# A change to a kernel

A Trainium2 kernel in raw Bass. Each change is traced through the code before it is run; then its result is given, and at the end why.

## The inputs

The reference program's inputs, by name, type and shape:

~~~text
x: float32 [16, 128, 128]
ctx_1024: float32 [16, 128, 128]
L0_attn_gamma1: float32 [128]
L0_attn_beta1: float32 [128]
L0_attn_wq: float32 [128, 16, 8]
L0_attn_wk: float32 [128, 16, 8]
L0_attn_wv: float32 [128, 16, 8]
L0_attn_wo: float32 [16, 8, 128]
L0_attn_w1: float32 [128, 512]
L0_attn_b1: float32 [512]
L0_attn_w2: float32 [512, 128]
L0_attn_b2: float32 [128]
L0_xattn_q_w: float32 [128, 128]
L0_xattn_q_b: float32 [128]
L0_xattn_kv_w: float32 [256, 128]
L0_xattn_kv_b: float32 [256]
L0_xattn_qn_w: float32 [8]
L0_xattn_qn_b: float32 [8]
L0_xattn_kn_w: float32 [8]
L0_xattn_kn_b: float32 [8]
L0_xattn_out_w: float32 [128, 128]
L0_xattn_out_b: float32 [128]
L0_ffn_W1: float32 [8, 128, 512]
L0_ffn_b1: float32 [8, 512]
L0_ffn_W2: float32 [8, 512, 128]
L0_ffn_b2: float32 [8, 128]
~~~

## The kernel

This version passes the check below. Parts that the changes do not touch are left out, as marked.

~~~python
from contextlib import ExitStack
import numpy as np
import concourse.bass as bass
from concourse import mybir
F32 = mybir.dt.float32
BF16 = mybir.dt.bfloat16
I32 = mybir.dt.int32
U32 = mybir.dt.uint32
ALU = mybir.AluOpType
ACT = mybir.ActivationFunctionType
AX = mybir.AxisListType
P = 128
B = 16
H = 16
HD = 8
GB = 4
G = B // GB
W = GB * P
NTOK = B * P
NF = 4
NE = 8
SLOTS = B + NE - 1
ROW = P + 4
STAB = 0.001
LN_EXP = "natural_log_exp_and_others"
NO_TOKEN = 65536.0
TERMS_K = (0, 0, 0, 1, 1, 2)
TERMS_Q = (0, 1, 2, 0, 1, 0)
KROWS = HD * len(TERMS_K)
AHEAD = 3
RING = 4
HALF = 64
CONSTS = ("ident", "center", "mean8", "same_head", "rotate", "cos", "sin", "lower", "ones", "row0")
def constants():
    i = np.arange(P)
    same = (i[:, None] // HD == i[None, :] // HD).astype(np.float32)
    d = i % 64 // 8
    feature = 16 * (i % 8) + 8 * (i // 64) + d
    permute = (i[:, None] == feature[None, :]).astype(np.float32)
    freq = 1.0 / 10000.0 ** (np.arange(0, HD, 2, dtype=np.float32) / HD)
    ang = np.arange(P, dtype=np.float32)[None, :] * freq[d // 2][:, None]
    scale = HD ** -0.5
    rot = np.zeros((P, P), np.float32)
    rot[i[1::2], i[0::2]] = -1.0
    rot[i[0::2], i[1::2]] = 1.0
    row0 = np.zeros((P, P), np.float32)
    row0[0] = 1.0
    mats = {
        "ident": np.eye(P), "center": (np.eye(P) - same / HD) @ permute,
        "mean8": permute.T @ (same / HD) @ permute, "same_head": same, "rotate": permute.T @ rot @ permute, "cos": np.cos(ang) * scale, "sin": np.sin(ang) * scale,
        "lower": (i[:, None] < i[None, :]), "ones": np.ones((P, P)), "row0": row0,
    }
    small = np.zeros((P, 64), np.float32)
    small[:, 0:H] = i[:, None] // HD == np.arange(H)[None, :]
    small[:, 16:16 + NE] = np.arange(NE)[None, :]
    small[:, 32:48] = i[:, None] + P * np.arange(B)[None, :]
    return np.ascontiguousarray(np.concatenate([mats[n].astype(np.float32) for n in CONSTS] + [small], 1))
def decoder_layer(nc, x, ctx_in, attn_w, w1, w2, col_params, row_params, xw, eW1, eb1, eW2, eb2, consts, ones_row,
                  out):
    packed_scr = [nc.dram_tensor(f"{n}_packed_scratch", (2, len(TERMS_K), P // 2, NTOK), BF16).ap() for n in "kq"]
    sorted_scr = nc.dram_tensor("sorted_scratch", (SLOTS * P, ROW), F32).ap()
    out_rows = out.rearrange("b s e -> (b s) e")
    with ExitStack() as ctx:
        def sb(name, shape, dt=F32):
            return ctx.enter_context(nc.sbuf_tensor(name, shape, dt))
        def sem(name):
            return ctx.enter_context(nc.semaphore(name))
        X = sb("X", [P, NTOK])
        N = sb("N", [P, NTOK])
        LNT = sb("LNT", [P, NTOK])
        QP = sb("QP", [P, NTOK])
        KP = sb("KP", [P, NTOK])
        V = sb("V", [P, NTOK])
        ADD = sb("ADD", [P, NTOK])
        CTX = sb("CTX", [P, NTOK])
        KVS = sb("KVS", [P, B, P + H + 4])
        PART = sb("PART", [P, 2, 3, W], BF16)
        QPK = sb("QPK", [P, H // 2, NTOK], BF16)
        KPK = sb("KPK", [P, H // 2, NTOK], BF16)
        EW1 = sb("EW1", [P, NE, NF * P])
        EW2 = sb("EW2", [P, NE, NF, P])
        VAUG = sb("VAUG", [P, B, H, HD + 1])
        EXPS = CTX[:, :].rearrange("p (r w) -> p r w", r=4)
        qpk_f = QPK[:, :, :].rearrange("p i t -> p (i t)").bitcast(F32)
        kpk_f = KPK[:, :, :].rearrange("p i t -> p (i t)").bitcast(F32)
        HT = qpk_f[:, 0:4096].rearrange("p (r c w) -> p r c w", r=2, c=NF)
        CTXT = qpk_f[:, 4096:6144]
        X2 = KVS[:, :, 0:ROW]
        XS = kpk_f[:, 0:SLOTS * ROW].rearrange("p (s r) -> p s r", s=SLOTS)
        XST = qpk_f[:, 0:SLOTS * P]
        HE = kpk_f[:, SLOTS * ROW:SLOTS * ROW + 2 * NF * P].rearrange("p (c t) -> p c t", c=2 * NF)
        C = sb("C", [P, len(CONSTS) * P + 64])
        K = {n: C[:, i * P:(i + 1) * P] for i, n in enumerate(CONSTS)}
        head_mask = C[:, len(CONSTS) * P:len(CONSTS) * P + H]
        expert_no = C[:, len(CONSTS) * P + 16:len(CONSTS) * P + 16 + NE]
        token_no = C[:, len(CONSTS) * P + 32:len(CONSTS) * P + 48]
        WA = sb("WA", [P, 4, P])
        WQ, WK, WV, WO = (WA[:, n, :] for n in range(4))
        W1 = sb("W1", [P, NF * P])
        W2 = sb("W2", [P, NF, P])
        XW = sb("XW", [P, 4, P])
        XWT = sb("XWT", [P, 4, P])
        cols = sb("cols", [P, 18])
        GAMMA, BETA, QB, KB, QNW, QNB, KNW, KNB = (cols[:, i:i + 1] for i in range(8))
        QBC, KBC = cols[:, 16:17], cols[:, 17:18]
# ... lines 106 to 111 left out
        mv = sb("mv", [P, 4, B, 2])
        lnv = sb("lnv", [P, 4, B])
        rstd = sb("rstd", [P, 4, B])
        RD = sb("RD", [P, B, H])
        M = sb("M", [P, RING, H])
        NEGM = sb("NEGM", [H, RING, P], BF16)
# ... lines 118 to 120 left out
        OH = V[:, 0:P].rearrange("p (b e) -> p b e", e=NE)
# ... lines 122 to 127 left out
        XBS = ADD[:, 0:P]
        RES = ADD[:, P:3 * P].rearrange("p (a e) -> p a e", a=2)
        OUTN = ADD[:, 3 * P:4 * P]
# ... lines 131 to 134 left out
        ps = ctx.enter_context(nc.psum_tensor("ps", [P, 8, W], F32))
        def cs(g):
            return slice(g * W, (g + 1) * W)
        def blk(t, b):
            return t[:, b * P:(b + 1) * P]
        def rows_of(t, g):
            return t[:, cs(g)].rearrange("p (b e) -> p b e", b=GB)
        def bank_rows(bank):
            return ps[:, bank, :].rearrange("p (b e) -> p b e", b=GB)
# ... lines 144 to 168 left out
        s_x1b = sem("s_x1b")
# ... lines 170 to 177 left out
        s_aff = [sem("s_aff_k"), sem("s_aff_q")]
        s_hi = [sem("s_hi_k"), sem("s_hi_q")]
        s_r1 = [sem("s_r1_k"), sem("s_r1_q")]
        s_mid = [sem("s_mid_k"), sem("s_mid_q")]
        s_lo = [sem("s_lo_k"), sem("s_lo_q")]
        s_scr = [sem("s_scr_k"), sem("s_scr_q")]
        s_pack = [[sem(f"s_pack_k{g}") for g in range(G)], [sem(f"s_pack_q{g}") for g in range(G)]]
        s_qc = sem("s_qc"); s_rot = sem("s_rot"); s_t1 = sem("s_t1"); s_t2 = sem("s_t2"); s_qh = sem("s_qh")
        s_sm = sem("s_sm"); s_max = sem("s_max")
        s_mT = sem("s_mT"); s_negm = sem("s_negm")
        s_mrow = [sem(f"s_mrow{n}") for n in range(RING)]
        s_sc = sem("s_sc"); s_exp = sem("s_exp"); s_pv = sem("s_pv")
        s_rd2 = sem("s_rd2"); s_on = sem("s_on")
        s_oT = sem("s_oT"); s_oTs = sem("s_oTs"); s_pr = sem("s_pr"); s_y2 = sem("s_y2"); s_x2 = sem("s_x2")
        s_x2id = sem("s_x2id")
        s_rt = sem("s_rt")
        s_oh = sem("s_oh"); s_rank = sem("s_rank")
        s_pos = sem("s_pos"); s_cnt = sem("s_cnt")
        s_fillm = sem("s_fillm"); s_sort = sem("s_sort"); s_xs = sem("s_xs")
        s_xsT = sem("s_xsT"); s_xst = sem("s_xst")
        s_eb2 = sem("s_eb2")
        s_h = sem("s_h"); s_ha = sem("s_ha"); s_hb = sem("s_hb"); s_ye = sem("s_ye")
        s_xb = sem("s_xb"); s_res = sem("s_res"); s_est = sem("s_est"); s_emv = sem("s_emv")
        s_elv = sem("s_elv"); s_ers = sem("s_ers"); s_outn = sem("s_outn")
        s_tokf = sem("s_tokf"); s_tok = sem("s_tok"); s_out = sem("s_out")
        block = ctx.enter_context(nc.Block())
        @block.sync
        def _(sp):
            xv = x.rearrange("b s e -> s b e")
            for g in range(G):
                sp.dma_start(rows_of(X, g), xv[:, g * GB:(g + 1) * GB, :]).then_inc(ld_x[g], 16)
            sp.dma_start(C[:, :], consts).then_inc(ld_const, 16)
            sp.dma_start(cols[:, 0:12], col_params).then_inc(ld_small, 16)
            sp.dma_start(WA[:, :, :], attn_w.rearrange("n e f -> e n f")).then_inc(ld_attn, 16)
            sp.dma_start(W1[:, :], w1).then_inc(ld_ffn, 16)
            sp.dma_start(W2[:, :, :], w2.rearrange("(c p) e -> p c e", p=P)).then_inc(ld_ffn, 16)
            sp.dma_start(rows[:, :, :], row_params[None, :, :].to_broadcast([P, 3, P])).then_inc(ld_rows, 16)
            sp.dma_start(CTX[:, :].rearrange("p (b e) -> p b e", b=B), ctx_in.rearrange("b s e -> s b e")).then_inc(ld_ctx, 16)
            sp.dma_start(XW[:, :, :], xw.rearrange("n o i -> o n i")).then_inc(ld_xw, 16)
            sp.dma_start(EB1[:, :, :], eb1).then_inc(ld_exp, 16)
            sp.dma_start(EW1[:, :, :], eW1.rearrange("e d f -> d e f")).then_inc(ld_exp, 16)
            sp.dma_start(EW2[:, :, :, :], eW2.rearrange("e (c p) d -> p e c d", p=P)).then_inc(ld_exp, 16)
            for r in (KROWS, HALF + KROWS):
                sp.dma_start(KPK[r:r + 1, :, :], ones_row).then_inc(ld_ones, 16)
            for t, (pack, terms) in enumerate(((KPK, TERMS_K), (QPK, TERMS_Q))):
                scr = packed_scr[t]
                for g in range(G):
                    for n in range(3):
                        sp.wait_ge((s_hi, s_mid, s_lo)[n][t], g + 1)
                        for m in [m for m, part in enumerate(terms) if part == n]:
                            sp.dma_start(scr[:, m, :, cs(g)], PART[:, g % 2, n, :]).then_inc(s_scr[t], 16)
                    sp.wait_ge(s_scr[t], 16 * len(terms) * (g + 1))
                    if t == 1 and g == 0:
                        sp.wait_ge(s_kc, G)
                        sp.wait_ge(s_v2, G)
                        sp.wait_ge(s_f2, G)
                    for r in range(2):
                        sp.dma_start(pack[HALF * r:HALF * r + KROWS, :, cs(g)],
                                     scr[r].rearrange("m (d i) s -> (m d) i s", d=HD)[:, :, cs(g)]).then_inc(s_pack[t][g], 16)
            sp.wait_ge(s_qc, G)
            sp.dma_start(EB2, eb2[None, :, :].to_broadcast([P, NE, P])).then_inc(ld_eb2, 16)
            for b in range(B):
                sp.wait_ge(s_negm, b + 1)
                sp.dma_start(QPK[KROWS:HALF + KROWS + 1:HALF, :, b * P:(b + 1) * P],
                             NEGM[:, b % RING, :]).then_inc(s_mrow[b % RING], 16)
            sp.wait_ge(s_sort, 16 * B)
            sp.wait_ge(s_sc, 4 * B)
            sp.dma_start(XS, sorted_scr.rearrange("(s p) r -> p s r", p=P)).then_inc(s_xs, 16)
        @block.tensor
        def _(pe):
            mm = nc.tensor.matmul
            def transposes(bank, src, g, done, k=GB):
                for j in range(k):
                    last = nc.tensor.transpose(ps[:, bank, j * P:(j + 1) * P], blk(src, g * GB + j), K["ident"])
                last.then_inc(done, 1)
            pe.wait_ge(ld_const, 16)
            def norm_T(n):
                for g in range(G):
                    pe.wait_ge(s_norm[n], g + 1)
                    if g >= 2:
                        pe.wait_ge(s_lnT[n], g - 1)
                    transposes(g % 2, N, g, s_nT[n])
# ... lines 260 to 315 left out
            def ffn1(g):
                pe.wait_ge(s_lnT[1], g + 1)
                for c in range(NF):
                    if g >= 1:
                        pe.wait_ge(s_g1, NF * (g - 1) + c + 1)
                    mm(ps[:, 4 + c, :], W1[:, c * P:(c + 1) * P], LNT[:, cs(g)], start=True, stop=True).then_inc(s_f1, 1)
            def ffn2(g):
                pe.wait_ge(s_g1, NF * (g + 1))
                if g == 0:
                    pe.wait_ge(s_add, G)
                if g >= 2:
                    pe.wait_ge(s_g2, g - 1)
                for j in range(GB):
                    o = ps[:, 2 + g % 2, j * P:(j + 1) * P]
                    for c in range(NF):
                        mm(o, HT[:, g % 2, c, j * P:(j + 1) * P], W2[:, c, :], start=(c == 0), stop=False)
                    last = mm(o, K["row0"], rows[:, 0, :], start=False, stop=True)
                last.then_inc(s_f2, 1)
# ... lines 334 to 354 left out
            for g in range(G):
# ... lines 356 to 361 left out
                if g == 0:
                    pe.wait_ge(s_xwt, 2)
                mm(ps[:, 2 + g % 2, :], XWT[:, 1, :], CTXT[:, cs(g)], start=True, stop=True).then_inc(s_kc, 1)
                if g == 0:
                    pe.wait_ge(s_g1, NF * G)
# ... lines 367 to 372 left out
                if g >= 2:
                    pe.wait_ge(s_lv[0], g - 1)
                mm(ps[:, 6 + g % 2, :], K["mean8"], QP[:, cs(g)], start=True, stop=True).then_inc(s_var[0], 1)
            pe.wait_ge(s_cTs, G)
            norm_T(2)
            for g in range(G):
# ... lines 379 to 381 left out
                if g >= 2:
                    pe.wait_ge(s_n8[1], g - 1)
                mm(ps[:, 2 + g % 2, :], XWT[:, 0, :], LNT[:, cs(g)], start=True, stop=True).then_inc(s_qc, 1)
                pe.wait_ge(s_sq[1], g + 1)
                if g == 0:
                    pe.wait_ge(s_lv[0], G)
                if g >= 2:
                    pe.wait_ge(s_lv[1], g - 1)
                mm(ps[:, 6 + g % 2, :], K["mean8"], QP[:, cs(g)], start=True, stop=True).then_inc(s_var[1], 1)
            for g in range(G):
                pe.wait_ge(s_aff[1], g + 1)
                if g == 0:
                    pe.wait_ge(s_vaug, G)
                if g >= 2:
                    pe.wait_ge(s_t2, g - 1)
                mm(ps[:, 4 + g % 2, :], K["rotate"], V[:, cs(g)], start=True, stop=True).then_inc(s_rot, 1)
            def unit(u):
                b, r = divmod(u, 4)
                return b, r % 2, r // 2
            def scores_for_max(u):
                b, par, half = unit(u)
                if u % (4 * GB) == 0:
                    pe.wait_ge(s_pack[0][b // GB], 32)
                    pe.wait_ge(s_pack[1][b // GB], 32)
                if u == 0:
                    pe.wait_ge(s_lnT[2], G)
                if u >= 2:
                    pe.wait_ge(s_max, u - 1)
                t = slice(b * P, (b + 1) * P)
                for j in range(4):
                    last = mm(ps[:, u % 2, j * P:(j + 1) * P], QPK[HALF * par:HALF * par + KROWS, 4 * half + j, t],
                              KPK[HALF * par:HALF * par + KROWS, 4 * half + j, t], start=True, stop=True)
                last.then_inc(s_sm, 1)
            def max_T(b):
                pe.wait_ge(s_max, 4 * (b + 1))
                if b == 0:
                    pe.wait_ge(s_lv[1], G)
                if b >= 1:
                    pe.wait_ge(s_negm, b)
                nc.tensor.transpose(ps[0:H, 7, 0:P], M[:, b % RING, :], K["ident"]).then_inc(s_mT, 1)
            def scores(u):
                b, par, half = unit(u)
                if u % 4 == 0:
                    pe.wait_ge(s_mrow[b % RING], 16 * (b // RING + 1))
                if u == 0:
                    pe.wait_ge(ld_ones, 32)
                    pe.wait_ge(s_n8[1], G)
                    pe.wait_ge(s_t2, G)
                if u >= 3:
                    pe.wait_ge(s_exp, u - 2)
                t = slice(b * P, (b + 1) * P)
                for j in range(4):
                    last = mm(ps[:, 2 + u % 3, j * P:(j + 1) * P], KPK[HALF * par:HALF * par + KROWS + 1, 4 * half + j, t],
                              QPK[HALF * par:HALF * par + KROWS + 1, 4 * half + j, t], start=True, stop=True)
                last.then_inc(s_sc, 1)
            def times_v(u):
                b, par, half = unit(u)
                pe.wait_ge(s_exp, u + 1)
                if u % 4 == 0 and b >= 2:
                    pe.wait_ge(s_on, b - 1)
                if u == 0:
                    pe.wait_ge(s_vaug, G)
                for j in range(4):
                    h = 2 * (4 * half + j) + par
                    last = mm(ps[:, 5 + b % 2, h * 9:h * 9 + 9], EXPS[:, u % 4, j * P:(j + 1) * P], VAUG[:, b, h, :],
                              start=True, stop=True)
                last.then_inc(s_pv, 1)
            for b in range(AHEAD):
                for r in range(4):
                    scores_for_max(4 * b + r)
                max_T(b)
            for u in range(4 * B):
                b, r = divmod(u, 4)
                scores(u)
                if b + AHEAD < B:
                    scores_for_max(u + 4 * AHEAD)
                if u >= 2:
                    times_v(u - 2)
                if r == 0 and 1 <= b and b + AHEAD - 1 < B:
                    max_T(b + AHEAD - 1)
            times_v(4 * B - 2)
            times_v(4 * B - 1)
            for g in range(G):
                pe.wait_ge(s_on, GB * (g + 1))
                if g == 0:
                    pe.wait_ge(s_max, 4 * B)
                    pe.wait_ge(s_exp, 4 * B)
                if g >= 2:
                    pe.wait_ge(s_oTs, g - 1)
                transposes(g % 2, KP, g, s_oT)
            for g in range(G):
                pe.wait_ge(s_oTs, g + 1)
                if g >= 2:
                    pe.wait_ge(s_y2, g - 1)
                for j in range(GB):
                    last = mm(ps[:, 2 + g % 2, j * P:(j + 1) * P], blk(QP, g * GB + j), XWT[:, 3, :], start=True, stop=True)
                last.then_inc(s_pr, 1)
            pe.wait_ge(s_oh, 1)
            pe.wait_ge(s_negm, B)
            oh = OH[:, :, :].rearrange("p b e -> p (b e)")
            mm(ps[:, 7, 0:P], K["lower"], oh, start=True, stop=True)
            mm(ps[:, 7, P:2 * P], K["ones"], oh, start=True, stop=True).then_inc(s_rank, 1)
            pe.wait_ge(s_xs, 16)
            pe.wait_ge(s_oTs, G)
            for n in range((SLOTS + 3) // 4):
                if n >= 2:
                    pe.wait_ge(s_xst, n - 1)
                k = min(4, SLOTS - 4 * n)
                for j in range(k):
                    last = nc.tensor.transpose(ps[:, n % 2, j * P:(j + 1) * P], XS[:, 4 * n + j, 0:P], K["ident"])
                last.then_inc(s_xsT, 1)
            pe.wait_ge(s_xst, (SLOTS + 3) // 4)
            pe.wait_ge(s_y2, G)
            pe.sem_inc(s_ye, 1)
            pe.wait_ge(ld_exp, 16 * 3)
            reg = [pe.value_load(cnti[0:1, 1, h:h + 1], min_val=0, max_val=SLOTS) for h in range(NE + 1)]
            for h in range(NE):
                with pe.Fori(reg[h], reg[h + 1]) as t:
                    pe.wait_ge(s_hb, t + 1)
                    pe.wait_ge(s_ha, t + 1)
                    for c in range(2 * NF):
                        e = (h + c // NF) % NE
                        last = mm(ps[:, c // NF, (c % NF) * P:(c % NF + 1) * P], EW1[:, e, (c % NF) * P:(c % NF + 1) * P],
                                  XST[:, bass.ds(t * P, P)], start=True, stop=True)
                    last.then_inc(s_h, 1)
# ... lines 507 to 514 left out
        def _(act):
            A = nc.scalar.activation
            def inv_std(n, g, eps):
                act.wait_ge(s_mv[n], g + 1)
                b = slice(g * GB, (g + 1) * GB)
                A(lnv[:, n, b], mv[:, n, b, 1], ACT.Ln, bias=eps).then_inc(s_lnv[n], 1)
                act.wait_ge(s_lnv[n], g + 1)
                A(rstd[:, n, b], lnv[:, n, b], ACT.Exp, scale=-0.5).then_inc(s_rstd[n], 1)
            nc.scalar.preload_act_table_set(LN_EXP)
            for g in range(G):
                inv_std(0, g, 1e-6)
            def affine_T(n):
                for g in range(G):
                    act.wait_ge(s_nT[n], g + 1)
                    A(LNT[:, cs(g)], ps[:, g % 2, :], ACT.Identity, bias=BETA, scale=GAMMA).then_inc(s_lnT[n], 1)
            act.wait_ge(ld_small, 16)
            affine_T(0)
            for g in range(G):
                act.wait_ge(s_kv, 2 * g + 2)
                nc.scalar.copy(V[:, cs(g)], ps[:, 5 + 2 * (g % 2), :]).then_inc(s_v, 1)
            for g in range(G):
                act.wait_ge(s_attT, g + 1)
                nc.scalar.copy(QP[:, cs(g)], ps[:, g % 2, :]).then_inc(s_attTs, 1)
            for g in range(G):
                inv_std(1, g, 1e-6)
            affine_T(1)
            for g in range(G + 1):
                if g < G:
                    for c in range(NF):
                        act.wait_ge(s_f1, NF * g + c + 1)
                        if g >= 2 and c == 0:
                            act.wait_ge(s_f2, g - 1)
                        A(HT[:, g % 2, c, :], ps[:, 4 + c, :], ACT.Gelu, bias=B1C[:, c:c + 1]).then_inc(s_g1, 1)
                if g >= 1:
                    act.wait_ge(s_f2, g)
                    A(LNT[:, cs(g - 1)], ps[:, 2 + (g - 1) % 2, :], ACT.Gelu).then_inc(s_g2, 1)
            act.wait_ge(s_prep, 1)
            nc.scalar.copy(XWT[:, :, :].rearrange("p n e -> p (n e)"), ps[:, 7, :]).then_inc(s_xwt, 1)
            nc.scalar.copy(cols[:, 16:18], ps[:, 6, 0:2]).then_inc(s_xwt, 1)
            nc.scalar.preload_act_table_set(LN_EXP)
            for g in range(G):
                act.wait_ge(s_cT, g + 1)
                nc.scalar.copy(CTXT[:, cs(g)], ps[:, g % 2, :]).then_inc(s_cTs, 1)
            def square(t, g, done_mm, bias):
                act.wait_ge(done_mm, g + 1)
                if t == 1:
                    act.wait_ge(s_lo[0], g + 1)
                A(QP[:, cs(g)], ps[:, 2 + g % 2, :], ACT.Square, bias=bias).then_inc(s_sq[t], 1)
            def head_inv_std(t, g):
                act.wait_ge(s_var[t], g + 1)
                A(KP[:, cs(g)], ps[:, 6 + g % 2, :], ACT.Ln, bias=1e-6).then_inc(s_lv[t], 1)
                act.wait_ge(s_lv[t], g + 1)
                A(KP[:, cs(g)], KP[:, cs(g)], ACT.Exp, scale=-0.5).then_inc(s_rs[t], 1)
            def parts(t, g, src, rest):
                act.wait_ge((s_aff[0], s_qh)[t], g + 1)
                if g >= 2:
                    act.wait_ge(s_scr[t], 16 * len(TERMS_K) * (g - 1))
                if t == 1 and g < 2:
                    act.wait_ge(s_scr[0], 16 * len(TERMS_K) * G)
                nc.scalar.copy(PART[:, g % 2, 0, :], src[:, cs(g)]).then_inc(s_hi[t], 1)
                act.wait_ge(s_r1[t], g + 1)
                nc.scalar.copy(PART[:, g % 2, 1, :], rest[:, cs(g)]).then_inc(s_mid[t], 1)
            for g in range(G + 1):
                if g < G:
# ... lines 579 to 584 left out
            for g in range(G):
                act.wait_ge(s_nT[2], g + 1)
                nc.scalar.copy(LNT[:, cs(g)], ps[:, g % 2, :]).then_inc(s_lnT[2], 1)
            for g in range(G):
                square(1, g, s_qc, QBC)
                head_inv_std(1, g)
            for g in range(G):
                parts(1, g, ADD, KP)
            def negate_max(b):
                act.wait_ge(s_mT, b + 1)
                if b >= RING:
                    act.wait_ge(s_mrow[b % RING], 16 * (b // RING))
                A(NEGM[:, b % RING, :], ps[0:H, 7, 0:P], ACT.Copy, scale=-1.0).then_inc(s_negm, 1)
            for b in range(AHEAD):
                negate_max(b)
            for u in range(4 * B):
                b, r = divmod(u, 4)
                act.wait_ge(s_sc, u + 1)
                if u >= 4:
                    act.wait_ge(s_pv, u - 3)
                A(EXPS[:, u % 4, :], ps[:, 2 + u % 3, :], ACT.Exp).then_inc(s_exp, 1)
                if r == 0 and 1 <= b and b + AHEAD - 1 < B:
                    negate_max(b + AHEAD - 1)
            for g in range(G):
                act.wait_ge(s_oT, g + 1)
                nc.scalar.copy(QP[:, cs(g)], ps[:, g % 2, :]).then_inc(s_oTs, 1)
            for g in range(G):
                act.wait_ge(s_y2, g + 1)
                b = slice(g * GB, (g + 1) * GB)
                A(lnv[:, 3, b], mv[:, 3, b, 1], ACT.Ln, bias=1e-5).then_inc(s_elv, 1)
                act.wait_ge(s_elv, g + 1)
                A(rstd[:, 3, b], lnv[:, 3, b], ACT.Exp, scale=-0.5).then_inc(s_ers, 1)
            for n in range((SLOTS + 3) // 4):
                act.wait_ge(s_xsT, n + 1)
                k = min(4, SLOTS - 4 * n)
                nc.scalar.copy(XST[:, 4 * n * P:(4 * n + k) * P], ps[:, n % 2, 0:k * P]).then_inc(s_xst, 1)
            act.wait_ge(s_cnt, 1)
            nc.scalar.preload_act_table_set(LN_EXP)
            act.sem_inc(s_ha, 1)
            act.wait_ge(ld_exp, 16 * 3)
            reg = [act.value_load(cnti[0:1, 1, h:h + 1], min_val=0, max_val=SLOTS) for h in range(NE + 1)]
            for h in range(NE):
                with act.Fori(reg[h], reg[h + 1]) as t:
                    act.wait_ge(s_h, t + 1)
# ... lines 629 to 632 left out
                    act.wait_ge(s_emv, t + 1)
                    A(emv[:, 2:3], emv[:, 1:2], ACT.Ln, bias=1e-5).then_inc(s_elv, 1)
                    act.wait_ge(s_elv, t + G + 1)
                    A(emv[:, 3:4], emv[:, 2:3], ACT.Exp, scale=-0.5).then_inc(s_ers, 1)
        @block.vector
        def _(dve):
            ts, tt, stt = nc.vector.tensor_scalar, nc.vector.tensor_tensor, nc.vector.scalar_tensor_tensor
            n_st = [0]
            def mean_var(src, n, g, done):
                for j in range(GB):
                    b = g * GB + j
                    nc.vector.bn_stats(st[:, b, :], src(b)).then_inc(s_st, 1)
                    n_st[0] += 1
                for j in range(GB):
                    b = g * GB + j
                    dve.wait_ge(s_st, n_st[0] - GB + 1 + j)
                    last = nc.vector.bn_aggr(mv[:, n, b, :], st[:, b, :])
                last.then_inc(done, 1)
            def normalise(dst, src, n, g, ready, done):
                dve.wait_ge(ready, g + 1)
                for j in range(GB):
                    b = g * GB + j
                    last = ts(dst(b), src(b), mv[:, n, b, 0:1], rstd[:, n, b:b + 1], ALU.subtract, ALU.mult)
                last.then_inc(done, 1)
# ... lines 657 to 661 left out
            for g in range(G):
                dve.wait_ge(s_q, g + 1)
                ts(QP[:, cs(g)], ps[:, 2 + g % 2, :], 0.0, STAB, ALU.max, ALU.add).then_inc(s_qp, 1)
                dve.wait_ge(s_kv, 2 * g + 1)
                ts(KP[:, cs(g)], ps[:, 4 + 2 * (g % 2), :], 0.0, STAB, ALU.max, ALU.add).then_inc(s_kp, 1)
            dve.wait_ge(ld_const, 16)
            for g in range(G):
# ... lines 669 to 673 left out
            for g in range(G):
                dve.wait_ge(s_num, g + 1)
                for i in range(2):
                    o = ps[:, 4 + 2 * (g % 2) + i, :].rearrange("p (b e) -> p b e", b=2)
                    b = slice(g * GB + 2 * i, g * GB + 2 * i + 2)
                    nc.vector.reciprocal(RD[:, b, :], o[:, :, P:P + H]).then_inc(s_rd1, 1)
                for j in range(GB):
                    b = g * GB + j
# ... lines 682 to 686 left out
            for g in range(G):
                dve.wait_ge(s_ao, g + 1)
                tt(ADD[:, cs(g)], ps[:, 2 + g % 2, :], X[:, cs(g)], ALU.add).then_inc(s_add, 1)
                dve.wait_ge(s_add, g + 1)
                mean_var(lambda b: blk(ADD, b), 1, g, s_mv[1])
            for g in range(G):
                normalise(lambda b: blk(N, b), lambda b: blk(ADD, b), 1, g, s_rstd[1], s_norm[1])
            for g in range(G):
                dve.wait_ge(s_g2, g + 1)
                dve.wait_ge(s_2x, g + 1)
                tt(LNT[:, cs(g)], LNT[:, cs(g)], X[:, cs(g)], ALU.add).then_inc(s_y, 1)
                dve.wait_ge(s_y, g + 1)
                mean_var(lambda b: blk(LNT, b), 2, g, s_mv[2])
            def head_norm(t, g, bias):
                dve.wait_ge(s_rs[t], g + 1)
                stt(out=V[:, cs(g)], in0=ps[:, 2 + g % 2, :], scalar=bias, in1=KP[:, cs(g)],
                    op0=ALU.add, op1=ALU.mult).then_inc(s_n8[t], 1)
            dve.wait_ge(s_va1, 1)
            dve.wait_ge(ld_rows, 16)
            dve.wait_ge(s_xwt, 2)
# ... lines 707 to 718 left out
            for g in range(G):
                dve.wait_ge(s_rot, g + 1)
                tt(QP[:, cs(g)].rearrange("p (b s) -> p b s", b=GB), bank_rows(4 + g % 2),
                   K["sin"][:, None, :].to_broadcast([P, GB, P]), ALU.mult).then_inc(s_t2, 1)
                dve.wait_ge(s_t1, g + 1)
                dve.wait_ge(s_t2, g + 1)
                tt(ADD[:, cs(g)], ADD[:, cs(g)], QP[:, cs(g)], ALU.add).then_inc(s_qh, 1)
            def maxima(u):
                b, r = divmod(u, 4)
                par, half = r % 2, r // 2
                dve.wait_ge(s_sm, u + 1)
                if r == 0 and b >= RING:
                    dve.wait_ge(s_mT, b - RING + 1)
                c = par * 8 + half * 4
                nc.vector.tensor_reduce(M[:, b % RING, c:c + 4], bank_rows(u % 2), AX.X, ALU.max).then_inc(s_max, 1)
            def attention_rows(b):
                dve.wait_ge(s_pv, 4 * (b + 1))
                o = ps[:, 5 + b % 2, 0:H * 9].rearrange("p (h d) -> p h d", d=9)
                nc.vector.reciprocal(RD[:, b, :], o[:, :, HD]).then_inc(s_rd2, 1)
                dve.wait_ge(s_rd2, b + 1)
                tt(blk(KP, b).rearrange("p (h d) -> p h d", d=HD), o[:, :, 0:HD],
                   RD[:, b, :][:, :, None].to_broadcast([P, H, HD]), ALU.mult).then_inc(s_on, 1)
            for u in range(4 * AHEAD):
                maxima(u)
            for u in range(4 * B):
                b, r = divmod(u, 4)
                if u + 4 * AHEAD < 4 * B:
                    maxima(u + 4 * AHEAD)
                if r == 2 and b >= 1:
                    attention_rows(b - 1)
            attention_rows(B - 1)
            for g in range(G):
                dve.wait_ge(s_pr, g + 1)
                dve.wait_ge(s_x1b, g + 1)
                tt(N[:, cs(g)], ps[:, 2 + g % 2, :], X[:, cs(g)], ALU.add).then_inc(s_y, 1)
                dve.wait_ge(s_y, G + g + 1)
                mean_var(lambda b: blk(N, b), 3, g, s_y2)
            dve.wait_ge(s_x2id, 1)
            for g in range(G):
                normalise(lambda b: X2[:, b, 0:P], lambda b: blk(N, b), 3, g, s_ers, s_x2)
            steps = [0]
            def step(ins):
                steps[0] += 1
                ins.then_inc(s_rt, 1)
                dve.wait_ge(s_rt, steps[0])
            dve.wait_ge(s_x2, G)
            SUM, MAG, NEAR, UP, NEG, HH = (rt[:, i, :] for i in range(6))
            step(tt(SUM, X2[:, :, 0], X2[:, :, 1], ALU.add))
            step(stt(out=MAG, in0=SUM, scalar=-1.0, in1=SUM, op0=ALU.mult, op1=ALU.max))
            step(nc.vector.tensor_copy(rti[:, 0, :], MAG))
            step(nc.vector.tensor_copy(NEAR, rti[:, 0, :]))
            step(tt(UP, NEAR, MAG, ALU.is_gt))
# ... lines 771 to 798 left out
            step(nc.vector.tensor_copy(starts[:, 0, 1:NE + 1], cnt[:, c, :]))
            nc.vector.tensor_copy(cnti[:, 1, :], starts[:, 0, :]).then_inc(s_cnt, 1)
            step(ts(starts[:, 1, :], starts[:, 0, :], float(P), None, ALU.mult))
            step(tt(rank[:, :, :], ps[:, 7, 0:P].rearrange("p (b e) -> p b e", e=NE),
# ... lines 803 to 805 left out
            step(nc.vector.tensor_reduce(HH, rank[:, :, :], AX.X, ALU.add))
            nc.vector.tensor_copy(posu[:, :], HH).then_inc(s_pos, 1)
            dve.wait_ge(ld_exp, 16 * 3)
            dve.wait_ge(s_cnt, 1)
# ... lines 810 to 812 left out
            for h in range(NE):
                with dve.Fori(reg[h], reg[h + 1]) as t:
# ... lines 815 to 820 left out
                    dve.wait_ge(s_xb, t + 1)
                    stt(out=RES[:, 0, :], in0=ps[:, 2, 0:P], scalar=0.5, in1=XBS[:, :], op0=ALU.mult, op1=ALU.add).then_inc(s_res, 1)
                    dve.wait_ge(s_res, t + 2)
                    nc.vector.bn_stats(est[:, :], RES[:, 0, :]).then_inc(s_est, 1)
                    dve.wait_ge(s_cnt, 1)
                    dve.wait_ge(s_est, t + 1)
                    nc.vector.bn_aggr(emv[:, 0:2], est[:, :]).then_inc(s_emv, 1)
                    dve.wait_ge(s_ers, t + G + 1)
                    dve.wait_ge(s_out, t * 16 + 16)
                    ts(OUTN[:, :], RES[:, 0, :], emv[:, 0:1], emv[:, 3:4], ALU.subtract, ALU.mult).then_inc(s_outn, 1)
        @block.gpsimd
        def _(pool):
            ts, tt = nc.gpsimd.tensor_scalar, nc.gpsimd.tensor_tensor
            nc.gpsimd.memset(VAUG[:, :, :, :], 1.0).then_inc(s_va1, 1)
            nc.gpsimd.memset(fill[:, 0:P], 0.0).then_inc(s_fillm, 1)
            nc.gpsimd.memset(fill[:, P:ROW], NO_TOKEN).then_inc(s_fillm, 1)
            pool.wait_ge(s_fillm, 2)
            pool.dma_start(sorted_scr.rearrange("(s p) r -> p s r", p=P),
                           fill[:, None, :].to_broadcast([P, SLOTS, ROW])).then_inc(s_out, 16)
            for g in range(G):
                pool.wait_ge(s_add, g + 1)
                tt(X[:, cs(g)], X[:, cs(g)], ADD[:, cs(g)], ALU.add).then_inc(s_2x, 1)
            def low(t, g, src, rest):
                pool.wait_ge(s_hi[t], g + 1)
                tt(rest[:, cs(g)], src[:, cs(g)], PART[:, g % 2, 0, :], ALU.subtract).then_inc(s_r1[t], 1)
                pool.wait_ge(s_mid[t], g + 1)
                tt(PART[:, g % 2, 2, :], rest[:, cs(g)], PART[:, g % 2, 1, :], ALU.subtract).then_inc(s_lo[t], 1)
            for g in range(G):
                pool.wait_ge(s_n8[0], g + 1)
                ts(V[:, cs(g)], V[:, cs(g)], KNW, KNB, ALU.mult, ALU.add).then_inc(s_aff[0], 1)
                low(0, g, V, QP)
            for g in range(G):
                pool.wait_ge(s_norm[2], g + 1)
                tt(rows_of(X, g), rows_of(N, g), rows[:, 2, :][:, None, :].to_broadcast([P, GB, P]), ALU.add).then_inc(s_x1b, 1)
            for g in range(G):
                pool.wait_ge(s_n8[1], g + 1)
                ts(V[:, cs(g)], V[:, cs(g)], QNW, QNB, ALU.mult, ALU.add).then_inc(s_aff[1], 1)
                pool.wait_ge(s_aff[1], g + 1)
                tt(rows_of(ADD, g), rows_of(V, g), K["cos"][:, None, :].to_broadcast([P, GB, P]), ALU.mult).then_inc(s_t1, 1)
            for g in range(G):
                low(1, g, ADD, KP)
            pool.wait_ge(s_att, G)
            pool.wait_ge(s_num, G)
            nc.gpsimd.tensor_copy(X2[:, :, P:ROW], token_no[:, :, None].to_broadcast([P, B, ROW - P])).then_inc(s_x2id, 1)
            pool.wait_ge(ld_eb2, 16)
            pool.wait_ge(s_qc, G)
            tt(EB2P[:, 0:NE - 1, :], EB2[:, 0:NE - 1, :], EB2[:, 1:NE, :], ALU.add)
            tt(EB2P[:, NE - 1, :], EB2[:, NE - 1, :], EB2[:, 0, :], ALU.add).then_inc(s_eb2, 1)
            pool.wait_ge(s_eb2, 1)
            ts(EB2P[:, :, :], EB2P[:, :, :], 0.5, 1.0, ALU.mult, ALU.mult).then_inc(s_eb2, 1)
            pool.wait_ge(s_pos, 1)
            pool.wait_ge(s_x2, G)
            pool.wait_ge(s_out, 16)
            for b in range(B):
                pool.indirect_dma_start(sorted_scr, bass.IndirectOffsetOnAxis(ap=posu[:, b:b + 1], axis=0),
                                        X2[:, b, :], None).then_inc(s_sort, 16)
            pool.wait_ge(s_xs, 16)
            pool.wait_ge(s_cnt, 1)
# ... lines 879 to 881 left out
            for h in range(NE):
                with pool.Fori(reg[h], reg[h + 1]) as t:
                    pool.wait_ge(s_res, t + 1)
                    pool.wait_ge(s_h, t + 1)
                    tt(XBS[:, :], XS[:, bass.ds(t, 1), 0:P].rearrange("p a e -> p (a e)"), EB2P[:, h, :], ALU.add).then_inc(s_xb, 1)
                    pool.wait_ge(s_out, t * 16 + 16)
                    nc.gpsimd.tensor_copy(tok_u[:, :], XS[:, bass.ds(t, 1), P:P + 1].rearrange("p a e -> p (a e)")).then_inc(s_tok, 1)
                    pool.wait_ge(s_cnt, 1)
                    pool.wait_ge(s_tok, t + 1)
# ... lines 891 to 895 left out
def kernel(**inputs):
# ... lines 897 to 903 left out
    def give(name, v):
        arrays[name] = v = _np.ascontiguousarray(v)
        args.append(nc.dram_tensor(name, v.shape, _mybir.dt.from_np(v.dtype), kind="ExternalInput").ap())
    def per_unit(v):
        return _np.moveaxis(v.reshape(v.shape[:-1] + (NF, P)), -1, 0)
    def per_head(v):
        return _np.tile(_np.repeat(v, 8), 2)
    give("in_x_dram", a["x"])
    give("in_ctx_dram", a["ctx_1024"])
    give("in_attn_w_dram", _np.stack([a["L0_attn_wq"].reshape(P, P), a["L0_attn_wk"].reshape(P, P),
                                      a["L0_attn_wv"].reshape(P, P), a["L0_attn_wo"].reshape(P, P)]))
    give("in_w1_dram", a["L0_attn_w1"])
    give("in_w2_dram", a["L0_attn_w2"])
    kv_b = a["L0_xattn_kv_b"]
    give("in_col_params_dram", _np.stack(
        [a["L0_attn_gamma1"], a["L0_attn_beta1"], a["L0_xattn_q_b"], kv_b[:P]]
        + [per_head(a[f"L0_xattn_{n}"]) for n in ("qn_w", "qn_b", "kn_w", "kn_b")]
        + list(a["L0_attn_b1"].reshape(NF, P)), 1))
    give("in_row_params_dram", _np.stack([a["L0_attn_b2"], kv_b[P:], a["L0_xattn_out_b"]]))
    kv_w = a["L0_xattn_kv_w"]
    give("in_xw_dram", _np.stack([a["L0_xattn_q_w"], kv_w[:P], kv_w[P:], a["L0_xattn_out_w"]]))
    give("in_eW1_dram", a["L0_ffn_W1"])
    give("in_eb1_dram", per_unit(a["L0_ffn_b1"]))
    give("in_eW2_dram", a["L0_ffn_W2"])
    give("in_eb2_dram", a["L0_ffn_b2"])
    give("in_constants_dram", constants())
    give("in_ones_dram", _np.ones((1, H // 2, NTOK), _mybir.dt.np(BF16)))
    args.append(nc.dram_tensor("out_0_dram", (B, P, P), F32, kind="ExternalOutput").ap())
    decoder_layer(nc, *args)
    r = _run(nc, [arrays], core_ids=[0])
    return r.results[0]["out_0_dram"]
~~~

## The check

Each version is built for the chip and then run in the instruction-level simulator with its race detector on. The run must end, and the outputs must be finite and agree with the reference within bounds. A version can fail by a data race, a semaphore race, a deadlock, NaN or inf, wrong values, a read of memory that it has not written, or a refusal by the build. The simulator fills memory that was never written with NaN and refuses most reads of bytes that still belong to an earlier tile.

## Change 1, to the kernel above

~~~diff
--- before.py
+++ after.py
@@ -29,6 +29,7 @@
 KROWS = HD * len(TERMS_K)
 AHEAD = 3
 RING = 4
+TILE = 32
 HALF = 64
 CONSTS = ("ident", "center", "mean8", "same_head", "rotate", "cos", "sin", "lower", "ones", "row0")
 def constants():
@@ -79,7 +80,9 @@
         KPK = sb("KPK", [P, H // 2, NTOK], BF16)
         EW1 = sb("EW1", [P, NE, NF * P])
         EW2 = sb("EW2", [P, NE, NF, P])
-        VAUG = sb("VAUG", [P, B, H, HD + 1])
+        VA = sb("VA", [P, B * H * (HD + 1) + TILE])
+        VAUG = VA[:, 0:B * H * (HD + 1)].rearrange("p (b h d) -> p b h d", b=B, h=H)
+        OT = V[:, 0:2 * W].rearrange("p (r w) -> p r w", r=2)
         EXPS = CTX[:, :].rearrange("p (r w) -> p r w", r=4)
         qpk_f = QPK[:, :, :].rearrange("p i t -> p (i t)").bitcast(F32)
         kpk_f = KPK[:, :, :].rearrange("p i t -> p (i t)").bitcast(F32)
@@ -187,6 +190,7 @@
         s_mT = sem("s_mT"); s_negm = sem("s_negm")
         s_mrow = [sem(f"s_mrow{n}") for n in range(RING)]
         s_sc = sem("s_sc"); s_exp = sem("s_exp"); s_pv = sem("s_pv")
+        s_otc = sem("s_otc"); s_otT = sem("s_otT")
         s_rd2 = sem("s_rd2"); s_on = sem("s_on")
         s_oT = sem("s_oT"); s_oTs = sem("s_oTs"); s_pr = sem("s_pr"); s_y2 = sem("s_y2"); s_x2 = sem("s_x2")
         s_x2id = sem("s_x2id")
@@ -427,25 +431,47 @@
                     pe.wait_ge(ld_ones, 32)
                     pe.wait_ge(s_n8[1], G)
                     pe.wait_ge(s_t2, G)
-                if u >= 3:
-                    pe.wait_ge(s_exp, u - 2)
+                if u >= 2:
+                    pe.wait_ge(s_exp, u - 1)
                 t = slice(b * P, (b + 1) * P)
                 for j in range(4):
-                    last = mm(ps[:, 2 + u % 3, j * P:(j + 1) * P], KPK[HALF * par:HALF * par + KROWS + 1, 4 * half + j, t],
+                    last = mm(ps[:, 2 + u % 2, j * P:(j + 1) * P], KPK[HALF * par:HALF * par + KROWS + 1, 4 * half + j, t],
                               QPK[HALF * par:HALF * par + KROWS + 1, 4 * half + j, t], start=True, stop=True)
                 last.then_inc(s_sc, 1)
             def times_v(u):
                 b, par, half = unit(u)
                 pe.wait_ge(s_exp, u + 1)
                 if u % 4 == 0 and b >= 2:
-                    pe.wait_ge(s_on, b - 1)
+                    pe.wait_ge(s_otc, b - 1)
                 if u == 0:
                     pe.wait_ge(s_vaug, G)
                 for j in range(4):
-                    h = 2 * (4 * half + j) + par
-                    last = mm(ps[:, 5 + b % 2, h * 9:h * 9 + 9], EXPS[:, u % 4, j * P:(j + 1) * P], VAUG[:, b, h, :],
-                              start=True, stop=True)
+                    c = (b * H + 2 * (4 * half + j) + par) * (HD + 1)
+                    last = mm(ps[TILE * (u % 4):TILE * (u % 4 + 1), 5 + b % 2, j * P:(j + 1) * P], VA[:, c:c + TILE],
+                              EXPS[:, u % 4, j * P:(j + 1) * P], start=True, stop=True)
                 last.then_inc(s_pv, 1)
+            def results_T(b):
+                pe.wait_ge(s_otc, b + 1)
+                if b == 0:
+                    pe.wait_ge(s_t2, G)
+                if b >= 1:
+                    pe.wait_ge(s_on, b)
+                if b >= GB and b % GB == 0:
+                    pe.wait_ge(s_oTs, b // GB)
+                if b > GB and b % GB == 1:
+                    pe.wait_ge(s_y, G + b // GB)
+                for j in range(4):
+                    last = nc.tensor.transpose(ps[:, 4, j * P:(j + 1) * P], OT[:, b % 2, j * P:(j + 1) * P], K["ident"])
+                last.then_inc(s_otT, 1)
+            def rows_T(g):
+                pe.wait_ge(s_on, GB * (g + 1))
+                transposes(4, KP, g, s_oT)
+            def project(g):
+                pe.wait_ge(s_oTs, g + 1)
+                pe.wait_ge(s_on, min(GB * (g + 1) + 1, B))
+                for j in range(GB):
+                    last = mm(ps[:, 4, j * P:(j + 1) * P], blk(QP, g * GB + j), XWT[:, 3, :], start=True, stop=True)
+                last.then_inc(s_pr, 1)
             for b in range(AHEAD):
                 for r in range(4):
                     scores_for_max(4 * b + r)
@@ -459,30 +485,24 @@
                     times_v(u - 2)
                 if r == 0 and 1 <= b and b + AHEAD - 1 < B:
                     max_T(b + AHEAD - 1)
+                if r == 1 and b > GB and b % GB == 1:
+                    rows_T(b // GB - 1)
+                if r == 1 and b > GB and b % GB == 2:
+                    project(b // GB - 1)
+                if r == 3 and b >= 1:
+                    results_T(b - 1)
             times_v(4 * B - 2)
             times_v(4 * B - 1)
-            for g in range(G):
-                pe.wait_ge(s_on, GB * (g + 1))
-                if g == 0:
-                    pe.wait_ge(s_max, 4 * B)
-                    pe.wait_ge(s_exp, 4 * B)
-                if g >= 2:
-                    pe.wait_ge(s_oTs, g - 1)
-                transposes(g % 2, KP, g, s_oT)
-            for g in range(G):
-                pe.wait_ge(s_oTs, g + 1)
-                if g >= 2:
-                    pe.wait_ge(s_y2, g - 1)
-                for j in range(GB):
-                    last = mm(ps[:, 2 + g % 2, j * P:(j + 1) * P], blk(QP, g * GB + j), XWT[:, 3, :], start=True, stop=True)
-                last.then_inc(s_pr, 1)
+            results_T(B - 1)
+            rows_T(G - 1)
+            project(G - 1)
             pe.wait_ge(s_oh, 1)
             pe.wait_ge(s_negm, B)
             oh = OH[:, :, :].rearrange("p b e -> p (b e)")
             mm(ps[:, 7, 0:P], K["lower"], oh, start=True, stop=True)
             mm(ps[:, 7, P:2 * P], K["ones"], oh, start=True, stop=True).then_inc(s_rank, 1)
             pe.wait_ge(s_xs, 16)
-            pe.wait_ge(s_oTs, G)
+            pe.wait_ge(s_max, 4 * B)
             for n in range((SLOTS + 3) // 4):
                 if n >= 2:
                     pe.wait_ge(s_xst, n - 1)
@@ -491,7 +511,7 @@
                     last = nc.tensor.transpose(ps[:, n % 2, j * P:(j + 1) * P], XS[:, 4 * n + j, 0:P], K["ident"])
                 last.then_inc(s_xsT, 1)
             pe.wait_ge(s_xst, (SLOTS + 3) // 4)
-            pe.wait_ge(s_y2, G)
+            pe.wait_ge(s_exp, 4 * B)
             pe.sem_inc(s_ye, 1)
             pe.wait_ge(ld_exp, 16 * 3)
             reg = [pe.value_load(cnti[0:1, 1, h:h + 1], min_val=0, max_val=SLOTS) for h in range(NE + 1)]
@@ -597,23 +617,29 @@
                 A(NEGM[:, b % RING, :], ps[0:H, 7, 0:P], ACT.Copy, scale=-1.0).then_inc(s_negm, 1)
             for b in range(AHEAD):
                 negate_max(b)
+            def copy_oT(g):
+                act.wait_ge(s_oT, g + 1)
+                nc.scalar.copy(QP[:, cs(g)], ps[:, 4, :]).then_inc(s_oTs, 1)
+            def inv_std_x2(g):
+                act.wait_ge(s_y2, g + 1)
+                b = slice(g * GB, (g + 1) * GB)
+                A(lnv[:, 3, b], mv[:, 3, b, 1], ACT.Ln, bias=1e-5).then_inc(s_elv, 1)
+                act.wait_ge(s_elv, g + 1)
+                A(rstd[:, 3, b], lnv[:, 3, b], ACT.Exp, scale=-0.5).then_inc(s_ers, 1)
             for u in range(4 * B):
                 b, r = divmod(u, 4)
                 act.wait_ge(s_sc, u + 1)
                 if u >= 4:
                     act.wait_ge(s_pv, u - 3)
-                A(EXPS[:, u % 4, :], ps[:, 2 + u % 3, :], ACT.Exp).then_inc(s_exp, 1)
+                A(EXPS[:, u % 4, :], ps[:, 2 + u % 2, :], ACT.Exp).then_inc(s_exp, 1)
                 if r == 0 and 1 <= b and b + AHEAD - 1 < B:
                     negate_max(b + AHEAD - 1)
-            for g in range(G):
-                act.wait_ge(s_oT, g + 1)
-                nc.scalar.copy(QP[:, cs(g)], ps[:, g % 2, :]).then_inc(s_oTs, 1)
-            for g in range(G):
-                act.wait_ge(s_y2, g + 1)
-                b = slice(g * GB, (g + 1) * GB)
-                A(lnv[:, 3, b], mv[:, 3, b, 1], ACT.Ln, bias=1e-5).then_inc(s_elv, 1)
-                act.wait_ge(s_elv, g + 1)
-                A(rstd[:, 3, b], lnv[:, 3, b], ACT.Exp, scale=-0.5).then_inc(s_ers, 1)
+                if r == 1 and b > GB and b % GB == 1:
+                    copy_oT(b // GB - 1)
+                if r == 1 and b > GB and b % GB == 3:
+                    inv_std_x2(b // GB - 1)
+            copy_oT(G - 1)
+            inv_std_x2(G - 1)
             for n in range((SLOTS + 3) // 4):
                 act.wait_ge(s_xsT, n + 1)
                 k = min(4, SLOTS - 4 * n)
@@ -731,31 +757,47 @@
                     dve.wait_ge(s_mT, b - RING + 1)
                 c = par * 8 + half * 4
                 nc.vector.tensor_reduce(M[:, b % RING, c:c + 4], bank_rows(u % 2), AX.X, ALU.max).then_inc(s_max, 1)
+            def copy_results(b):
+                dve.wait_ge(s_pv, 4 * (b + 1))
+                if b >= 2:
+                    dve.wait_ge(s_otT, b - 1)
+                nc.vector.tensor_copy(OT[:, b % 2, :], ps[:, 5 + b % 2, :]).then_inc(s_otc, 1)
             def attention_rows(b):
-                dve.wait_ge(s_pv, 4 * (b + 1))
-                o = ps[:, 5 + b % 2, 0:H * 9].rearrange("p (h d) -> p h d", d=9)
+                dve.wait_ge(s_otT, b + 1)
+                o = ps[:, 4, :].rearrange("p (h d) -> p h d", h=H)
                 nc.vector.reciprocal(RD[:, b, :], o[:, :, HD]).then_inc(s_rd2, 1)
                 dve.wait_ge(s_rd2, b + 1)
                 tt(blk(KP, b).rearrange("p (h d) -> p h d", d=HD), o[:, :, 0:HD],
                    RD[:, b, :][:, :, None].to_broadcast([P, H, HD]), ALU.mult).then_inc(s_on, 1)
+            def add_x1(g):
+                dve.wait_ge(s_pr, g + 1)
+                dve.wait_ge(s_x1b, g + 1)
+                tt(N[:, cs(g)], ps[:, 4, :], X[:, cs(g)], ALU.add).then_inc(s_y, 1)
+                dve.wait_ge(s_y, G + g + 1)
+                mean_var(lambda b: blk(N, b), 3, g, s_y2)
+            def normalise_x2(g):
+                if g == 0:
+                    dve.wait_ge(s_x2id, 1)
+                normalise(lambda b: X2[:, b, 0:P], lambda b: blk(N, b), 3, g, s_ers, s_x2)
             for u in range(4 * AHEAD):
                 maxima(u)
             for u in range(4 * B):
                 b, r = divmod(u, 4)
                 if u + 4 * AHEAD < 4 * B:
                     maxima(u + 4 * AHEAD)
+                if r == 0 and b >= 2:
+                    attention_rows(b - 2)
+                if r == 2 and b > GB and b % GB == 2:
+                    add_x1(b // GB - 1)
+                if r == 2 and b > GB and b % GB == 3:
+                    normalise_x2(b // GB - 1)
                 if r == 2 and b >= 1:
-                    attention_rows(b - 1)
+                    copy_results(b - 1)
+            attention_rows(B - 2)
+            copy_results(B - 1)
             attention_rows(B - 1)
-            for g in range(G):
-                dve.wait_ge(s_pr, g + 1)
-                dve.wait_ge(s_x1b, g + 1)
-                tt(N[:, cs(g)], ps[:, 2 + g % 2, :], X[:, cs(g)], ALU.add).then_inc(s_y, 1)
-                dve.wait_ge(s_y, G + g + 1)
-                mean_var(lambda b: blk(N, b), 3, g, s_y2)
-            dve.wait_ge(s_x2id, 1)
-            for g in range(G):
-                normalise(lambda b: X2[:, b, 0:P], lambda b: blk(N, b), 3, g, s_ers, s_x2)
+            add_x1(G - 1)
+            normalise_x2(G - 1)
             steps = [0]
             def step(ins):
                 steps[0] += 1
@@ -831,7 +873,7 @@
         @block.gpsimd
         def _(pool):
             ts, tt = nc.gpsimd.tensor_scalar, nc.gpsimd.tensor_tensor
-            nc.gpsimd.memset(VAUG[:, :, :, :], 1.0).then_inc(s_va1, 1)
+            nc.gpsimd.memset(VA[:, :], 1.0).then_inc(s_va1, 1)
             nc.gpsimd.memset(fill[:, 0:P], 0.0).then_inc(s_fillm, 1)
             nc.gpsimd.memset(fill[:, P:ROW], NO_TOKEN).then_inc(s_fillm, 1)
             pool.wait_ge(s_fillm, 2)
@@ -921,7 +963,10 @@
         + list(a["L0_attn_b1"].reshape(NF, P)), 1))
     give("in_row_params_dram", _np.stack([a["L0_attn_b2"], kv_b[P:], a["L0_xattn_out_b"]]))
     kv_w = a["L0_xattn_kv_w"]
-    give("in_xw_dram", _np.stack([a["L0_xattn_q_w"], kv_w[:P], kv_w[P:], a["L0_xattn_out_w"]]))
+    place = _np.arange(H)
+    head = 8 * (place % 4 // 2) + 2 * (place // 4) + place % 2
+    out_w = a["L0_xattn_out_w"].reshape(P, H, HD)[:, head].reshape(P, P)
+    give("in_xw_dram", _np.stack([a["L0_xattn_q_w"], kv_w[:P], kv_w[P:], out_w]))
     give("in_eW1_dram", a["L0_ffn_W1"])
     give("in_eb1_dram", per_unit(a["L0_ffn_b1"]))
     give("in_eW2_dram", a["L0_ffn_W2"])
~~~

### Trace

**1. The hunks, in order.**
- `TILE = 32` is new.
- `VAUG` becomes a view of `VA`, which has 2304 + 32 columns. `OT` is `V[:, 0:1024]`, two slots of 512.
- `s_otc` and `s_otT` are new.
- PE: scores use banks 2 and 3. `times_v` writes 32-partition strips of banks 5 and 6. `results_T`, `rows_T` and `project` all use bank 4 and are placed inside the unit loop. The tail waits change to `s_max` and `s_exp`.
- ACT: `copy_oT` and `inv_std_x2` move into the loop.
- DVE: `copy_results` is new, `attention_rows` reads bank 4, and `add_x1` and `normalise_x2` move into the loop.
- Pool: the memset covers all of `VA`.
- Host: the columns of `out_w` are permuted by `head`.

**2. Bounds and initial contents of VA.** The largest `c` is (15·16+15)·9 = 2295, so `VA[:, c:c+32]` ends at 2327, under 2336. Every column gets 1.0 from the memset. The value writers are in omitted lines, but DVE has `dve.wait_ge(s_va1, 1)` and PE has `pe.wait_ge(s_vaug, G)` at u = 0. That covers the strip of b = 3, which spills into b = 4. The 23 surplus columns are finite values. The tensor grows by 128 bytes per partition.

**3. Is the new matmul legal?** Stationary is `[128, 32]`, moving `[128, 128]`, and output partitions start at 0, 32, 64 or 96. The Trainium skill (TensorE) allows an output at `32j:32j+32` as a column tile, and its list includes 96. Different column tiles may write one bank on disjoint partitions (PSUM page). Every matmul has `start=True, stop=True` on its own columns, so clearing bits in the bank and quadrant loses no partial sum. Row tiles of the scores: `2 + u % 2` puts par 0 in bank 2 and par 1 in bank 3, so two row tiles never share a bank.

**4. Numbers through the transpose.** Scores are laid out [key, query]. The result at partition 32r + d, column j·128 + q is feature d of head 2(4·half + j) + par for query q, with d = 8 as the denominator. Units r = 0..3 fill all 128 partitions and all 512 columns, so `copy_results` reads nothing unwritten. After transposing, column 128j + 32r + d is place 4j + r in the view `h=H`, whose d extent is 32. `o[:, :, HD]` is the denominator. The host's `8 * (place % 4 // 2) + 2 * (place // 4) + place % 2` equals 8·half + 2j + par. The weight is [out, in], so permuting its columns permutes the contraction index to match KP. Place 5 (j=1, r=1) gives head 3 both ways.

**5. Does OT overwrite live V?** V is last read by PE's rotation and the Pool's cosine product. DVE waits `s_rot` and `s_t1` through G before its attention loop, so both are complete. Slot reuse: `copy_results(b)` waits `s_otT` ≥ b−1, which means `results_T(b-2)` is complete; for b = 2 this is 1. `OH` shares `V[:, 0:P]`, but DVE reaches it after `attention_rows(15)` waited `s_otT` 16. Aliases in omitted lines 122 to 127 cannot be checked.

**6. Banks 5 and 6.** `times_v(8)` (b = 2) waits `s_otc` 1, so bank 5 has been copied. At b = 15 it waits 14, the copy of block 13 from bank 6. `copy_results(b)` waits `s_pv` 4(b+1). The rotation's use of bank 5 is closed by `s_t2` G in `scores(0)`; bank 6's variance use is closed by `s_lv[1]` G in `max_T(0)`.

**7. Bank 4, every handover.** `results_T(0)` waits `s_t2` G and `s_otc` 1. `results_T(1)` waits `s_on` 1. At b=5, `rows_T(0)` waits `s_on` 4, so `attention_rows(3)` has read. `results_T(4)` waits `s_oTs` 1. `project(0)` waits `s_oTs` 1 and `s_on` min(5,16) = 5. `results_T(5)` waits `s_y` ≥ 4+1, the add of `add_x1(0)`, since the previous phase left 4. The last in-loop round is `results_T(12)` with `s_oTs` 3, `project(2)` with `s_on` 13, and `results_T(13)` with `s_y` 7. The tail has `results_T(15)` with `s_on` 15, `rows_T(3)` with 16, and `project(3)` with `s_oTs` 4 and `s_on` 16. ACT and DVE never read the bank together, because each successor output waits for the previous reader.

**8. Scores banks and EXPS.** `scores(2)` waits `s_exp` 1, `scores(63)` waits 62: the exponential two units earlier. ACT still waits `s_pv` u−3 before reusing the EXPS slot.

**9. Can the engines block each other?** Take b = 5. DVE iteration 20 needs `s_sm` 33, issued by PE at iteration 20, then `s_otT` 4, from `results_T(3)` at PE iteration 19. That one needs `s_otc` 4, from DVE iteration 18. `rows_T(0)` at PE 21 needs `s_on` 4 from DVE 20. ACT 21 copies it after exponential 21, whose scores PE issued first. PE 22's scores need only exponential 20. PE 23 needs `s_oTs` 1 from ACT 21 and `s_otc` 5 from DVE 22, whose `s_pv` 20 came at PE 21.
At b=6, `project(0)` at PE 25 needs `s_on` 5 from DVE 24, and DVE 26 takes `s_pr` 1. PE 27 needs `s_y` 5 and `s_otc` 6, both from DVE 26.
At b=7, ACT 29 waits `s_y2` 1 from DVE 26 and DVE 30 waits `s_ers` 1.
Each dependence points to an earlier iteration or a line already issued in the same one. The tail is `results_T(14)` at PE 63, `attention_rows(14)`, `copy_results(15)`, `results_T(15)`, `attention_rows(15)`, `rows_T(3)`: no cycle.

**10. Does `s_x2id` stall DVE at b = 7?** Pool reaches it after `low(1, 3)`. That needs ACT's `parts(1, g)`, all before ACT's attention loop, and SP's packing, which precedes its mask-row loop. It does not depend on DVE's later work.

**11. Earlier writes to shared buffers.** `copy_oT(0)` writes QP while attention runs. ACT already waited `s_qh` for every g in `parts`, and DVE's read of QP precedes that increment. `attention_rows` writes KP block b; packing of its group was awaited before that block's scores. `add_x1` overwrites N after `s_x1b`, and PE's transposes of N precede `s_pr`. X2 lies on KVS; `s_x2id` follows `s_att` and `s_num` at G. RAW on statistics is closed by `s_y`, `s_st`, `s_y2`, `s_elv` and `s_ers`, each produced by one engine in order.

**12. Removed waits.** XS transposes reuse banks 0 and 1: `s_max` 4B now closes their readers. The expert result uses bank 2, whose last readers are exponentials: `s_exp` 4B. Bank 4's last reader, `add_x1(3)`, precedes the DVE work that releases `s_oh`.

**13. Weighing.** No fault found. The riskiest access is the rotating use of bank 4, closed by `s_on`, `s_oTs` and `pe.wait_ge(s_y, G + b // GB)`. Residual doubt lies in the builder's treatment of an output at partition 96 and in the omitted aliases. The forecast is that the version passes.

Verdict before the run: it passes the check (chance of passing: 85 in 100).

### Result

The version passed the check.

## Why change 1 passed

A near version failed with a data race:

~~~text
PsumBankConflict: PSUM bank conflict (core 0): PE WRITE(ps) and the earlier Activation READ(ps) both use PSUM bank 4, partitions 0-31, and nothing orders them: the earlier instruction is Activation instruction #141 and engine PE is only synchronized with Activation instructions through #140.
Prior Instruction I-2596 : ACT TensorCopy wait:S[s_oT]>=1 out=[dt.float32@QP_set:[[2048, 128], [1, 512]]] in=[dt.float32@ps_set+2048:[[4096, 128], [1, 512]]]  update:S[s_oTs]++1
[cut]
~~~

From that version to this one:

~~~diff
--- before.py
+++ after.py
@@ -457,7 +457,7 @@
                 if b >= 1:
                     pe.wait_ge(s_on, b)
-                if b >= GB + 1 and b % GB == 0:
+                if b >= GB and b % GB == 0:
                     pe.wait_ge(s_oTs, b // GB)
-                if b >= GB + 1 and b % GB == 1:
+                if b > GB and b % GB == 1:
                     pe.wait_ge(s_y, G + b // GB)
                 for j in range(4):
~~~

The tightest place is the shared bank 4. `rows_T(0)` writes it at unit 21, `copy_oT(0)` reads it on ACT, and `results_T(4)` overwrites it at unit 23. Only `pe.wait_ge(s_oTs, b // GB)`, with value 1 at b = 4, orders that overwrite after the read.

The near version's guard was `b >= GB + 1 and b % GB == 0`. With GB = 4 it is false at b = 4 and still true at 8 and 12, so exactly this first wait was lost. The remaining waits do not cover the copy: `s_otc` 5 and `s_on` 4 come from DVE. The ACT waits reach `s_exp` 22, whose exponential ACT issues just before `copy_oT(0)`.

The message fits: the earlier read is the ACT copy with `wait:S[s_oT]>=1`, input at ps+2048 (bank 4), and PE is synchronized only through #140 while the copy is #141. That #140 is the exponential of unit 21 is likely, not printed. The other changed condition, `b >= GB + 1` to `b > GB`, is the same test.

The deciding rule is in the message and on the PSUM page: accesses by two engines to one bank and quadrant must be ordered. The page records collisions as a hardware error with wrong or dropped data. The near version on a chip: not run.

The trace in hindsight. The forecast was right. Step 7 decided it, with "`results_T(4)` waits `s_oTs` 1", the very wait the near version lacked; step 9 supported it by placing that wait at PE 23 after ACT 21. Step 5 (aliases in left-out lines) and step 12 (what releases `s_oh`) rested partly on lines not printed. The pass settles that the build accepts an output at partition 96 and that no omitted alias fails in this run; it settles nothing about the chip.

To carry over. When several phases of a pipeline are folded into one shared PSUM bank, evaluate each handover guard at its first block, and check that the wait covers the engine that last read the bank, since waits on earlier work of that engine, or on other readers that had not themselves waited for that read, do not cover it.
